# A change to a kernel

A Trainium2 kernel in raw Bass. Each change is traced through the code before it is run; then its result is given, and at the end why.

## The inputs

From the reference program:

~~~python
kernel_name = 'mk_conv_seq_d1_conv_nhwc128_f384e9'
_drawn_inputs = setup_inputs
def setup_inputs(seed: int = 0):
    np.random.seed(seed)
    _w = jnp.asarray
    def _rec_inputs():
        import jax
        import jax.numpy as jnp
        _gk = jax.random.key(seed)
        x = -0.000125 + 0.9999 * jax.random.normal(jax.random.fold_in(_gk, 1), (1, 512, 512, 128), jnp.float32)
        return x
    x = _rec_inputs()
    def _L0_conv_setup():
        import jax, jax.numpy as jnp
        import numpy as np
        B, N, D = (1, 512, 128)
        LN_EPS = 1e-05
        key = jax.random.key(seed)
        ks = jax.random.split(key, 9)
        s = 1.0 / np.sqrt(D)
        return {'pair_rep': jax.random.normal(ks[0], (B, N, N, D), dtype=jnp.float32), 'Wa': jax.random.normal(ks[1], (D, D), dtype=jnp.float32) * s, 'ba': jnp.zeros((D,), dtype=jnp.float32), 'Wb': jax.random.normal(ks[2], (D, D), dtype=jnp.float32) * s, 'bb': jnp.zeros((D,), dtype=jnp.float32), 'Wg': jax.random.normal(ks[3], (D, D), dtype=jnp.float32) * s, 'bg': jnp.zeros((D,), dtype=jnp.float32), 'Wo': jax.random.normal(ks[4], (D, D), dtype=jnp.float32) * s, 'bo': jnp.zeros((D,), dtype=jnp.float32), 'gamma': jnp.ones((D,), dtype=jnp.float32), 'beta': jnp.zeros((D,), dtype=jnp.float32)}
    _L0_conv_all = _L0_conv_setup()
    _L0_conv_in = {k: v for k, v in _L0_conv_all.items() if k in ('Wa', 'ba', 'Wb', 'bb', 'Wg', 'bg', 'Wo', 'bo', 'gamma', 'beta', )}
    del _L0_conv_all
    return {
        "x": x,
        "L0_conv_Wa": _L0_conv_in["Wa"],
        "L0_conv_ba": _L0_conv_in["ba"],
        "L0_conv_Wb": _L0_conv_in["Wb"],
        "L0_conv_bb": _L0_conv_in["bb"],
        "L0_conv_Wg": _L0_conv_in["Wg"],
        "L0_conv_bg": _L0_conv_in["bg"],
        "L0_conv_Wo": _L0_conv_in["Wo"],
        "L0_conv_bo": _L0_conv_in["bo"],
        "L0_conv_gamma": _L0_conv_in["gamma"],
        "L0_conv_beta": _L0_conv_in["beta"],
    }
def setup_inputs(seed=0):
    import zlib
    import numpy as np
    out = dict(_drawn_inputs(seed))
    spreads = {'L0_conv_ba': (0.0, 0.1),
     'L0_conv_bb': (0.0, 0.1),
     'L0_conv_bg': (0.0, 0.1),
     'L0_conv_bo': (0.0, 0.8),
     'L0_conv_gamma': (1.0, 0.2),
     'L0_conv_beta': (0.0, 0.1)}
    factors = {}
    for name, (base, spread) in spreads.items():
        noise = np.random.default_rng([zlib.crc32(name.encode()), seed]).standard_normal(out[name].shape)
        drawn = base * np.exp(spread * noise) if base else spread * noise
        out[name] = jnp.asarray(drawn.astype(out[name].dtype))
    for name, factor in factors.items():
        out[name] = (out[name] * factor).astype(out[name].dtype)
    return out
~~~

## The kernel

This version passes the check below. Parts that the changes do not touch are left out, as marked.

~~~python
from contextlib import ExitStack
import numpy as np
import concourse.bass as bass
from concourse import mybir
from concourse.alu_op_type import AluOpType as ALU
F32 = mybir.dt.float32
F32R = mybir.dt.float32r
I32 = mybir.dt.int32
BF16 = mybir.dt.bfloat16
ACT = mybir.ActivationFunctionType
P = 128
N = 512
ROW_TILES = N // P
COL_BLOCK = 64
COL_BLOCKS = N // COL_BLOCK
UNITS = COL_BLOCKS * ROW_TILES
CHUNK_COLS = 16
QUARTERS = COL_BLOCK // CHUNK_COLS
CHUNK = CHUNK_COLS * P
CHUNKS = N * N // CHUNK
# ... lines 21 to 24 left out
EPS = 1e-5
class FinishConstants:
    LOADS = 9
    def __init__(self, nc, ctx):
        sb = lambda name, shape, dt=F32: ctx.enter_context(nc.sbuf_tensor(name, shape, dt))
        self.w_g = sb("w_g", [P, P])
        self.w_o = sb("w_o", [P, P])
        self.ident = sb("ident", [P, P])
        self.bias_g = sb("bias_g", [P, 1])
        self.gamma_b = sb("gamma_b", [P, P])
        self.beta_b = sb("beta_b", [P, P])
        self.ones3 = sb("ones3", [3, P], BF16)
        self.bo_split = sb("bo_split", [3, N], BF16)
        self.bo_rest = sb("bo_rest", [3, N])
        self.bo_part = sb("bo_part", [3, 3, N], BF16)
        self.bo_sum = sb("bo_sum", [3, N])
def project(nc, xT, Wa, Wb, ba, bb, ab_scratch, c, Wg, Wo, bg, bo, gamma, beta):
    PSUM_SLOTS = 4
    GCOLS = 4
    STEPS = COL_BLOCK // GCOLS
    QSTEPS = STEPS // QUARTERS
    with ExitStack() as ctx:
        sb = lambda name, shape, dt=F32: ctx.enter_context(nc.sbuf_tensor(name, shape, dt))
        sem = lambda name: ctx.enter_context(nc.semaphore(name))
        w_ab = sb("w_ab", [P, 2 * P])
        bias_ab = sb("bias_ab", [P, 2 * P])
        x_tile = sb("x_tile", [P, QUARTERS, CHUNK_COLS, P])
        stage = sb("stage", [P, 2, 2 * P, COL_BLOCK])
        ps = ctx.enter_context(nc.psum_tensor("ps_ab", [P, PSUM_SLOTS, GCOLS, 2 * P], F32))
        weights_in = sem("p1_weights_in")
        bias_in = sem("p1_bias_in")
        x_in = [sem(f"p1_x_in{q}") for q in range(QUARTERS)]
        products = sem("p1_products")
        staged = sem("p1_staged")
        stored = [sem(f"p1_stored{s}") for s in range(2)]
        consts_in = sem("consts_in")
        setup = sem("consts_setup")
        identity_ready = sem("identity_ready")
        bo_chain = sem("bo_chain")
        block = ctx.enter_context(nc.Block())
        @block.sync
        def _(sp):
            sp.dma_start(w_ab[:, 0:P], Wa).then_inc(weights_in, 16)
            sp.dma_start(w_ab[:, P:2 * P], Wb).then_inc(weights_in, 16)
            sp.dma_start(bias_ab[:, 0:P], ba[None, :].to_broadcast([P, P])).then_inc(bias_in, 16)
            sp.dma_start(bias_ab[:, P:2 * P], bb[None, :].to_broadcast([P, P])).then_inc(bias_in, 16)
            def store(cb, jt, unit):
                sp.wait_ge(staged, STEPS * (unit + 1))
                for ab in range(2):
                    sp.dma_start(
                        ab_scratch[:, ab, cb, jt, :, :].rearrange("g p f -> p g f"),
                        stage[:, jt % 2, ab * P:(ab + 1) * P, :].rearrange("p (g c) i -> p g (c i)", c=GROUP),
                    ).then_inc(stored[jt % 2], 16)
            def unit_step(cb, jt, first):
                unit = cb * ROW_TILES + jt
                for q in range(QUARTERS):
                    if not first:
                        sp.wait_ge(products, STEPS * (unit - 1) + QSTEPS * (q + 1))
                    sp.dma_start(x_tile[:, q, :, :].rearrange("p a b -> p (a b)"),
                                 xT[cb * QUARTERS + (jt * (N // CHUNK_COLS) + q), :, :]).then_inc(x_in[q], 16)
                if not first:
                    if jt:
                        store(cb, jt - 1, unit - 1)
                    else:
                        store(cb - 1, ROW_TILES - 1, unit - 1)
            for jt in range(ROW_TILES):
                unit_step(0, jt, jt == 0)
            with sp.Fori(1, COL_BLOCKS) as cb:
                for jt in range(ROW_TILES):
                    unit_step(cb, jt, False)
            store(COL_BLOCKS - 1, ROW_TILES - 1, UNITS - 1)
            for s in range(2):
                sp.wait_ge(stored[s], 16 * UNITS)
        @block.tensor
        def _(pe):
            pe.wait_ge(weights_in, 32)
            def unit_step(unit, primed):
                for q in range(QUARTERS):
                    pe.wait_ge(x_in[q], 16 * (unit + 1))
                    for g in range(QSTEPS):
                        step = unit * STEPS + (q * QSTEPS + g)
                        if primed or q:
                            pe.wait_ge(staged, step - (PSUM_SLOTS - 1))
                        for i in range(GCOLS):
                            last = nc.tensor.matmul(ps[:, g, i, :], x_tile[:, q, g * GCOLS + i, :], w_ab[:, :],
                                                    start=i % 2 == 0, stop=True, skip_group_check=True)
                        last.then_inc(products, 1)
            for jt in range(ROW_TILES):
                unit_step(jt, jt > 0)
            with pe.Fori(1, COL_BLOCKS) as cb:
                for jt in range(ROW_TILES):
                    unit_step(cb * ROW_TILES + jt, True)
        @block.scalar
        def _(act):
            act.dma_start(c.w_g[:, :], Wg).then_inc(consts_in, 16)
            act.dma_start(c.w_o[:, :], Wo).then_inc(consts_in, 16)
            act.dma_start(c.bias_g[:, :], bg[:, None]).then_inc(consts_in, 16)
            act.dma_start(c.gamma_b[:, :], gamma[None, :].to_broadcast([P, P])).then_inc(consts_in, 16)
            act.dma_start(c.beta_b[:, :], beta[None, :].to_broadcast([P, P])).then_inc(consts_in, 16)
            for t in range(N // P):
                act.dma_start(c.bo_rest[:, t * P:(t + 1) * P],
                              bo[None, :].to_broadcast([3, P])).then_inc(consts_in, 16)
            act.wait_ge(consts_in, 16 * c.LOADS)
        @block.gpsimd
        def _(pool):
            nc.gpsimd.memset(c.ident[:, :], 0.0).then_inc(setup, 1)
            nc.gpsimd.memset(c.ones3[:, :], 1.0).then_inc(setup, 1)
# ... lines 132 to 140 stand in the diff
            def unit_step(unit, jt, primed):
                if primed:
                    dve.wait_ge(stored[jt % 2], 16 * (unit - jt % 2))
                for s in range(STEPS):
                    dve.wait_ge(products, unit * STEPS + (s + 1))
                    nc.vector.tensor_tensor(
                        stage[:, jt % 2, :, s * GCOLS:(s + 1) * GCOLS],
                        ps[:, s % PSUM_SLOTS, :, :].rearrange("p i c -> p c i"),
                        bias_ab[:, :].unsqueeze(2).to_broadcast([P, 2 * P, GCOLS]), ALU.add).then_inc(staged, 1)
            def split_bo():
                dve.wait_ge(consts_in, 16 * c.LOADS)
                dve.wait_ge(identity_ready, 1)
                for i in range(3):
                    nc.vector.tensor_copy(c.bo_part[:, i, :], c.bo_rest[:, :]).then_inc(bo_chain, 1)
                    dve.wait_ge(bo_chain, 3 * i + 1)
                    nc.vector.tensor_tensor(c.bo_rest[:, :], c.bo_rest[:, :], c.bo_part[:, i, :],
                                            ALU.subtract).then_inc(bo_chain, 1)
                    if i == 0:
                        nc.vector.tensor_scalar(c.bo_sum[:, :], c.bo_part[:, 0, :], c.ident[0:3, 0:1], None,
                                                ALU.mult).then_inc(bo_chain, 1)
                    else:
                        nc.vector.scalar_tensor_tensor(c.bo_sum[:, :], c.bo_part[:, i, :], c.ident[0:3, i:i + 1],
                                                       c.bo_sum[:, :], ALU.mult, ALU.add).then_inc(bo_chain, 1)
                    dve.wait_ge(bo_chain, 3 * i + 3)
                nc.vector.tensor_copy(c.bo_split[:, :], c.bo_sum[:, :]).then_inc(bo_chain, 1)
            for jt in range(ROW_TILES):
                unit_step(jt, jt, jt >= 2)
            split_bo()
            with dve.Fori(1, COL_BLOCKS) as cb:
                for jt in range(ROW_TILES):
                    unit_step(cb * ROW_TILES + jt, jt, True)
def contract(nc, ab_scratch, u_scratch):
    FIRST_LOADS = [slice(0, 1), slice(1, 2), slice(2, 4)]
    with ExitStack() as ctx:
        sb = lambda name, shape, dt=F32: ctx.enter_context(nc.sbuf_tensor(name, shape, dt))
        sem = lambda name: ctx.enter_context(nc.semaphore(name))
        group_ab = sb("group_ab", [P, 2, 2, COL_BLOCKS, ROW_TILES, GROUP, COL_BLOCK], F32R)
        high = sb("ab_high", [P, 2, 2, ROW_TILES, N], F32R)
        b_lows = sb("b_low", [P, 2, ROW_TILES, N], F32R)
        u_out = sb("u_out", [P, 2, ROW_TILES, N])
        ps = ctx.enter_context(nc.psum_tensor("ps_u", [P, 2, ROW_TILES, N], F32))
        loaded = [sem(f"p2_loaded{s}") for s in range(2)]
        first_loaded = [sem(f"p2_first_loaded{n}") for n in range(len(FIRST_LOADS))]
        highs = sem("p2_highs")
        lows = sem("p2_lows")
        products = sem("p2_products")
        evacuated = sem("p2_evacuated")
        stored = [sem(f"p2_stored{s}") for s in range(2)]
        block = ctx.enter_context(nc.Block())
        def raw(slot, ab, c):
            return group_ab[:, slot, ab, :, :, c, :]
        def by_block(rows):
            return rows.rearrange("p t (b i) -> p b t i", i=COL_BLOCK)
        @block.sync
        def _(sp):
            def load(group, slot):
                for ab in range(2):
                    sp.dma_start(
                        group_ab[:, slot, ab].rearrange("p b t c i -> p (b t) (c i)").bitcast(F32),
                        ab_scratch[group, ab].rearrange("b t p f -> p (b t) f")).then_inc(loaded[slot], 16)
            def store(group, c):
                channel = group * GROUP + c
                sp.wait_ge(evacuated, channel + 1)
                for kt in range(ROW_TILES):
                    sp.dma_start(
                        u_scratch[channel, :, kt * P:(kt + 1) * P, :].rearrange("t k r -> k t r"),
                        u_out[:, c % 2, kt, :].rearrange("p (t r) -> p t r", r=P)).then_inc(stored[c % 2], 16)
            def group_step(group, slot, more):
                for c in range(GROUP):
                    store(group, c)
                if more:
                    sp.wait_ge(products, GROUP * (group + 1))
                    load(group + 2, slot)
            for n, channels in enumerate(FIRST_LOADS):
                for ab in range(2):
                    sp.dma_start(
                        group_ab[:, 0, ab, :, :, channels, :].rearrange("p b t c i -> p (b t) (c i)").bitcast(F32),
                        ab_scratch[0, ab].rearrange("b t p (c i) -> p (b t) c i", c=GROUP)[
                            :, :, channels, :].rearrange("p u c i -> p u (c i)")).then_inc(first_loaded[n], 16)
            load(1, 1)
            with sp.Fori(0, GROUPS // 2 - 1) as it:
                for slot in range(2):
                    group_step(it * 2 + slot, slot, True)
            for slot in range(2):
                group_step(GROUPS - 2 + slot, slot, False)
            for s in range(2):
                sp.wait_ge(stored[s], 16 * ROW_TILES * P // 2)
        @block.scalar
        def _(act):
            def cut_high(group, slot, c, primed):
                if isinstance(group, int) and group == 0:
                    for n, channels in enumerate(FIRST_LOADS):
                        if channels.start == c:
                            act.wait_ge(first_loaded[n], 32)
                elif c == 0:
                    act.wait_ge(loaded[slot], 16 * group + 16 * slot)
                if primed:
                    act.wait_ge(products, group * GROUP + (c - 1))
                for ab in range(2):
                    nc.scalar.activation(by_block(high[:, c % 2, ab]), raw(slot, ab, c).bitcast(F32),
                                         ACT.Copy).then_inc(highs, 1)
            def evacuate(group, c, primed):
                act.wait_ge(products, group * GROUP + (c + 1))
                if primed:
                    act.wait_ge(stored[c % 2], 16 * ROW_TILES // 2 * (group * GROUP + c - c % 2))
                nc.scalar.activation(u_out[:, c % 2, :, :], ps[:, c % 2, :, :], ACT.Copy).then_inc(evacuated, 1)
            def group_step(group, slot, first, last):
                for c in range(GROUP):
                    evacuate(group, c, not (first and c < 2))
                    if c < 2:
                        cut_high(group, slot, c + 2, True)
                    elif not last:
                        cut_high(group + 1, 1 - slot, c - 2, True)
            cut_high(0, 0, 0, False)
            cut_high(0, 0, 1, False)
            for slot in range(2):
                group_step(slot, slot, slot == 0, False)
            with act.Fori(1, GROUPS // 2 - 1) as it:
                for slot in range(2):
                    group_step(it * 2 + slot, slot, False, False)
            for slot in range(2):
                group_step(GROUPS - 2 + slot, slot, False, slot == 1)
        @block.vector
        def _(dve):
            with dve.Fori(0, GROUPS // 2) as it:
                for slot in range(2):
                    for c in range(GROUP):
                        channel = it * (2 * GROUP) + (slot * GROUP + c)
                        for ab in range(2):
                            dve.wait_ge(highs, channel * 2 + (ab + 1))
                            low = by_block(b_lows[:, c % 2]) if ab else raw(slot, 0, c)
                            nc.vector.tensor_tensor(low, raw(slot, ab, c).bitcast(F32),
                                                    by_block(high[:, c % 2, ab]).bitcast(F32), ALU.subtract).then_inc(lows, 1)
        @block.tensor
        def _(pe):
            def channel_step(group, slot, c, primed):
                channel = group * GROUP + c
                pe.wait_ge(lows, channel * 2 + 2)
                if primed:
                    pe.wait_ge(evacuated, channel - 1)
                for kt in range(ROW_TILES):
                    columns = slice(kt * P, (kt + 1) * P)
                    for jt in range(ROW_TILES):
                        a_high = high[:, c % 2, 0, jt, :]
                        a_low = group_ab[:, slot, 0, :, jt, c, :]
                        b_high = high[:, c % 2, 1, jt, columns]
                        b_low = b_lows[:, c % 2, jt, columns]
                        acc = ps[:, c % 2, kt, :]
                        nc.tensor.matmul(acc, b_high, a_high, start=jt == 0, stop=False)
                        nc.tensor.matmul(acc, b_high, a_low, start=False, stop=False)
                        last = nc.tensor.matmul(acc, b_low, a_high, start=False, stop=jt == ROW_TILES - 1)
                last.then_inc(products, 1)
            for slot in range(2):
                for c in range(GROUP):
                    channel_step(slot, slot, c, slot > 0 or c >= 2)
            with pe.Fori(1, GROUPS // 2) as it:
                for slot in range(2):
# ... lines 298 to 319 stand in the diff
        x_t = sb("x_t", [P, RING, SUBS, N])
# ... lines 321 to 336 stand in the diff
        u_in = [sem(f"p3_u_in{s}") for s in range(RING)]
        gate_sums = sem("p3_gate_sums")
# ... lines 339 to 350 stand in the diff
            return lap + (k + by) // BODY, (k + by) % BODY
        def at_least(lap, k, bound):
            return not isinstance(lap, int) or lap * BODY + k >= bound
        def exists(lap, k, ahead):
            return not isinstance(lap, int) or lap * BODY + k + ahead < STEPS
        def run_steps(engine, body):
            for k in range(BODY):
                body(0, k)
            with engine.Fori(1, LOOPS) as lap:
                for k in range(BODY):
                    body(lap, k)
            for k in range(STEPS - LOOPS * BODY):
                body(LOOPS, k)
        def o_step(k):
            return o_t[:, k // SUBS, k % SUBS * TILES:(k % SUBS + 1) * TILES, :]
        @block.sync
        def _(sp):
            def load(chunk, slot):
                sp.dma_start(x_t[:, slot].rearrange("p a b -> p (a b)"), xT[chunk]).then_inc(x_in[slot], 16)
# ... lines 370 to 377 stand in the diff
                load(chunk + RING, slot)
            for chunk in range(RING):
# ... lines 380 to 391 stand in the diff
        def _(pe):
            def gate_product(lap, k):
                step = lap * BODY + k
                if k % SUBS == 0:
                    pe.wait_ge(x_in[k // SUBS], lap * 16 + 16)
                if at_least(lap, k, 2):
                    pe.wait_ge(gateds, step - 1)
                nc.tensor.matmul(ps_g[:, k % 2, :], c.w_g[:, :], x_t[:, k // SUBS, k % SUBS, :],
                                 start=True, stop=True).then_inc(gate_sums, 1)
            def output(lap, k):
                step = lap * BODY + k
                bank = k % BANKS
                if at_least(lap, k, BANKS):
                    pe.wait_ge(normed, step - (BANKS - 1))
                pe.wait_ge(gateds, step + 1)
                rows = [slice(t * P, (t + 1) * P) for t in range(TILES)]
                for t in range(TILES):
                    nc.tensor.matmul(ps_o[:, bank, t, :], x_t[:, k // SUBS, k % SUBS, rows[t]], c.ident[:, :],
                                     is_transpose=True, start=t == 0, stop=False, skip_group_check=True)
                nc.tensor.matmul(ps_o[:, bank].rearrange("p t c -> p (t c)"), c.ones3[:, :], c.bo_split[:, :],
                                 start=False, stop=False, skip_group_check=True)
                for t in range(TILES):
                    last = nc.tensor.matmul(ps_o[:, bank, t, :], gated[:, k % SUBS, rows[t]], c.w_o[:, :],
                                            start=False, stop=True, skip_group_check=True)
                last.then_inc(outputs, 1)
            def body(lap, k):
                output(lap, k)
                if exists(lap, k, AHEAD):
                    gate_product(*moved(lap, k, AHEAD))
            for k in range(AHEAD):
                gate_product(0, k)
            run_steps(pe, body)
        @block.scalar
        def _(act):
            def sigmoid(lap, k):
                step = lap * BODY + k
                act.wait_ge(gate_sums, step + 1)
                nc.scalar.activation(ps_g[:, k % 2, :], ps_g[:, k % 2, :], ACT.Sigmoid,
                                     bias=c.bias_g[:, 0:1]).then_inc(gates, 1)
            def normalise(lap, k):
                batch = k // BATCH
                if k % BATCH == 0:
                    act.wait_ge(shifts, lap * BATCHES + (batch + 1))
                if k % SUBS == 0 and at_least(lap, k, BODY):
                    act.wait_ge(stored[k // SUBS], lap * 16)
# ... lines 437 to 444 stand in the diff
                    normalise(*moved(lap, k, -NORM_LAG))
                if exists(lap, k, AHEAD):
                    sigmoid(*moved(lap, k, AHEAD))
            for k in range(AHEAD):
                sigmoid(0, k)
            run_steps(act, body)
            for step in range(STEPS - NORM_LAG, STEPS):
                normalise(*moved(0, step, 0))
        @block.vector
        def _(dve):
            def gating(lap, k):
                step = lap * BODY + k
                slot, sub = k // SUBS, k % SUBS
                if sub == 0:
                    dve.wait_ge(u_in[slot], lap * 16 + 16)
                dve.wait_ge(gates, step + 1)
                if at_least(lap, k, SUBS):
                    dve.wait_ge(outputs, step - (SUBS - 1))
                nc.vector.tensor_tensor(gated[:, sub, :], ps_g[:, k % 2, :], u_t[:, slot, sub, :],
                                        ALU.mult).then_inc(gateds, 1)
# ... lines 465 to 616 stand in the diff
    u_values = u_store[:, 0:N * N]
    ctx = ExitStack()
    with ctx:
        c = FinishConstants(nc, ctx)
        project(nc, xT, Wa, Wb, ba, bb, ab_scratch, c, Wg, Wo, bg, bo, gamma, beta)
        contract(nc, ab_scratch, u_values.rearrange("c (t k r) -> c t k r", t=ROW_TILES, k=N))
        finish(nc, xT, c, u_values.rearrange("c (m f) -> c m f", m=CHUNKS), out)
_NAMES = ["L0_conv_Wa", "L0_conv_ba", "L0_conv_Wb", "L0_conv_bb", "L0_conv_Wg", "L0_conv_bg",
          "L0_conv_Wo", "L0_conv_bo", "L0_conv_gamma", "L0_conv_beta"]
def kernel(**inputs):
    import concourse.bacc as bacc
    from concourse.bass_utils import run_bass_kernel_spmd
    nc = bacc.Bacc("TRN2", target_bir_lowering=False, num_devices=1)
    x = np.asarray(inputs["x"])[0]
    blocks = N // CHUNK_COLS
    x = x.reshape(ROW_TILES, P, blocks, CHUNK_COLS, P).transpose(0, 2, 4, 3, 1)
    arrays = {"in_xT": np.ascontiguousarray(x).reshape(CHUNKS, P, CHUNK)}
    for name in _NAMES:
        arrays["in_" + name] = np.ascontiguousarray(inputs[name])
    args = [nc.dram_tensor(n, a.shape, mybir.dt.from_np(a.dtype), kind="ExternalInput").ap()
            for n, a in arrays.items()]
    out = nc.dram_tensor("out_dram", (CHUNKS, P, CHUNK), F32, kind="ExternalOutput").ap()
    build(nc, *args, out)
    r = run_bass_kernel_spmd(nc, [arrays], core_ids=[0])
    got = np.asarray(r.results[0]["out_dram"]).reshape(ROW_TILES, blocks, P, CHUNK_COLS, P)
    return np.ascontiguousarray(got.transpose(0, 2, 1, 3, 4)).reshape(1, N, N, P)
~~~

## The check

Each version is built for the chip and then run in the instruction-level simulator with its race detector on. The run must end, and the outputs must be finite and agree with the reference within bounds. A version can fail by a data race, a semaphore race, a deadlock, NaN or inf, wrong values, a read of memory that it has not written, or a refusal by the build. The simulator fills memory that was never written with NaN and refuses most reads of bytes that still belong to an earlier tile. The race detector takes semaphore waits and drains, with what follows from them, as order. Queue order serves between TensorE's matmuls and transposes, except in the row-tile case below; on another engine it does not order a compute instruction's write after an earlier compute instruction's read, whatever the distance. It also counts as data races, when nothing orders them, two engines on one PSUM bank and 32-partition quadrant, reads included; two matmuls from different row tiles of one tiling mode into one bank and quadrant; and two Pool instructions in which different Q7 cores both read or both write the same 16 partitions, the cores being counted from each operand's start partition. A wait on an engine's compute instruction covers its earlier compute instructions. Most reads of SBUF or PSUM bytes last written under another tensor's name are refused, padding included.

## Change 1, to the kernel above

~~~diff
--- before.py
+++ after.py
@@ -132,9 +132,6 @@
             pool.wait_ge(setup, 2)
             nc.gpsimd.affine_select(out=c.ident[:, :], in_=c.ident[:, :], compare_op=ALU.not_equal, fill=1.0,
                                     base=0, pattern=[[-1, P]], channel_multiplier=1).then_inc(identity_ready, 1)
-            pool.wait_ge(consts_in, 16 * c.LOADS)
-            nc.gpsimd.tensor_scalar(c.gamma_b[:, :], c.gamma_b[:, :], 2.0, None, ALU.mult).then_inc(setup, 1)
-            pool.wait_ge(setup, 3)
         @block.vector
         def _(dve):
             dve.wait_ge(bias_in, 32)
@@ -298,22 +295,21 @@
                     for c in range(GROUP):
                         channel_step(it * 2 + slot, slot, c, True)
 def finish(nc, xT, c, u_scratch, out):
-    RING = 3
+    RING = 5
     TILES = 4
     SUBS = CHUNK_COLS // TILES
     STEPS = CHUNKS * SUBS
     BODY = RING * SUBS
     LOOPS = STEPS // BODY
-    BANKS = 6
+    BANKS = 5
     AHEAD = 2
-    BETA_SPLIT = 3
-    BATCH = 3
+    BATCH = 2
     BATCH_TILES = BATCH * TILES
     BATCHES = BODY // BATCH
     ROOT_ROUNDS = 3
     ROOT_SEED = float(0x5F3759DF)
-    CHAIN = 8 + 3 * ROOT_ROUNDS - 1
-    NORM_LAG, GAMMA_LAG, BETA_LAG = 5, 6, 7
+    CHAIN = 2 + 3 * ROOT_ROUNDS
+    NORM_LAG = 4
     with ExitStack() as ctx:
         sb = lambda name, shape, dt=F32: ctx.enter_context(nc.sbuf_tensor(name, shape, dt))
         sem = lambda name: ctx.enter_context(nc.semaphore(name))
@@ -321,16 +317,10 @@
         u_t = sb("u_t", [P, RING, SUBS, N])
         o_t = sb("o_t", [P, RING, CHUNK_COLS, P])
         gated = sb("gated", [P, SUBS, N])
-        stats = sb("stats", [P, BATCHES, BATCH_TILES, 6])
-        sums = sb("sums", [P, BATCHES, BATCH_TILES, 2])
-        diff = sb("diff", [P, BATCHES, BATCH_TILES])
-        sqdiff = sb("sqdiff", [P, BATCHES, BATCH_TILES])
-        var_part = sb("var_part", [P, BATCHES, BATCH_TILES])
-        var = sb("var", [P, BATCHES, BATCH_TILES])
-        scale = sb("scale", [P, BATCHES, ROOT_ROUNDS + 1, BATCH_TILES])
-        root = sb("root", [P, BATCHES, ROOT_ROUNDS, BATCH_TILES])
-        residual = sb("residual", [P, BATCHES, ROOT_ROUNDS, BATCH_TILES])
-        shift = sb("shift", [P, BATCHES, BATCH_TILES])
+        stats = sb("stats", [P, 2, BATCH_TILES, 6])
+        scale = sb("scale", [P, 2, ROOT_ROUNDS + 1, BATCH_TILES])
+        shift = sb("shift", [P, 2, BATCH_TILES])
+        ps_small = ctx.enter_context(nc.psum_tensor("ps_small", [P, 2, 5, BATCH_TILES], F32))
         ps_g = ctx.enter_context(nc.psum_tensor("ps_g", [P, 2, N], F32))
         ps_o = ctx.enter_context(nc.psum_tensor("ps_o", [P, BANKS, TILES, P], F32))
         x_in = [sem(f"p3_x_in{s}") for s in range(RING)]
@@ -339,12 +329,13 @@
         gates = sem("p3_gates")
         gateds = sem("p3_gateds")
         outputs = sem("p3_outputs")
+        measured = sem("p3_measured")
+        moments = sem("p3_moments")
         chain = sem("p3_chain")
         shifts = sem("p3_shifts")
         normed = sem("p3_normed")
         scaled = sem("p3_scaled")
-        finished_pool = sem("p3_finished_pool")
-        finished_dve = sem("p3_finished_dve")
+        finished = sem("p3_finished")
         stored = [sem(f"p3_stored{s}") for s in range(RING)]
         block = ctx.enter_context(nc.Block())
         def moved(lap, k, by):
@@ -370,8 +361,7 @@
                 sp.dma_start(u_t[:, slot].rearrange("p a b -> p (a b)"),
                              u_scratch[:, chunk, :]).then_inc(u_in[slot], 16)
             def store(chunk, slot):
-                sp.wait_ge(finished_pool, SUBS * (chunk + 1))
-                sp.wait_ge(finished_dve, SUBS * (chunk + 1))
+                sp.wait_ge(finished, chunk + 1)
                 sp.dma_start(out[chunk], o_t[:, slot].rearrange("p a b -> p (a b)")).then_inc(stored[slot], 16)
             def reload(chunk, slot):
                 sp.wait_ge(outputs, SUBS * (chunk + 1))
@@ -380,12 +370,14 @@
                 load(chunk, chunk)
             reload(0, 0)
             reload(1, 1)
-            with sp.Fori(0, (CHUNKS - 5) // RING) as lap:
+            with sp.Fori(0, (CHUNKS - RING - 2) // RING) as lap:
                 for slot in range(RING):
                     store(lap * RING + slot, slot)
                     reload(lap * RING + (slot + 2), (slot + 2) % RING)
-            for chunk in range(CHUNKS - 5, CHUNKS):
+            for chunk in range((CHUNKS - RING - 2) // RING * RING, CHUNKS):
                 store(chunk, chunk % RING)
+                if chunk + 2 + RING < CHUNKS:
+                    reload(chunk + 2, (chunk + 2) % RING)
             for slot in range(RING):
                 sp.wait_ge(stored[slot], 16 * len(range(slot, CHUNKS, RING)))
         @block.tensor
@@ -437,8 +429,8 @@
                 for t in range(TILES):
                     i = k % BATCH * TILES + t
                     last = nc.scalar.activation(o_step(k)[:, t, :], ps_o[:, k % BANKS, t, :], ACT.Identity,
-                                                scale=scale[:, batch, ROOT_ROUNDS, i:i + 1],
-                                                bias=shift[:, batch, i:i + 1])
+                                                scale=scale[:, batch % 2, ROOT_ROUNDS, i:i + 1],
+                                                bias=shift[:, batch % 2, i:i + 1])
                 last.then_inc(normed, 1)
             def body(lap, k):
                 if at_least(lap, k, NORM_LAG):
@@ -465,152 +457,123 @@
             def statistics(lap, k, t):
                 if t == 0:
                     dve.wait_ge(outputs, lap * BODY + (k + 1))
-                return nc.vector.bn_stats(stats[:, k // BATCH, k % BATCH * TILES + t, :], ps_o[:, k % BANKS, t, :])
-            def on_chain(lap, batch, count):
-                dve.wait_ge(chain, lap * (CHAIN * BATCHES) + (CHAIN * batch + count))
-            def differences(lap, b):
+                nc.vector.bn_stats(stats[:, k // BATCH % 2, k % BATCH * TILES + t, :],
+                                   ps_o[:, k % BANKS, t, :]).then_inc(measured, 1)
+            def moment(lap, k, t):
+                dve.wait_ge(measured, lap * (BODY * TILES) + (k * TILES + t + 1))
+                i = k % BATCH * TILES + t
+                nc.vector.bn_aggr(ps_small[:, k // BATCH % 2, 0:2, i],
+                                  stats[:, k // BATCH % 2, i, :]).then_inc(moments, 1)
+            def small(b):
+                mean, var, v, product, correction = (ps_small[:, b % 2, n, :] for n in range(5))
+                return mean, var, v, product, correction
+            def on_chain(lap, b, count):
+                dve.wait_ge(chain, lap * (CHAIN * BATCHES) + (CHAIN * b + count))
+            def variance(lap, b):
+                _, var, v, _, _ = small(b)
+                dve.wait_ge(moments, lap * (BODY * TILES) + (b + 1) * BATCH_TILES)
+                nc.vector.tensor_scalar(v, var, EPS, None, ALU.add).then_inc(chain, 1)
+            def root_seed(lap, b):
+                _, _, v, _, _ = small(b)
                 on_chain(lap, b, 1)
-                nc.vector.tensor_tensor(diff[:, b], stats[:, b, :, 1], stats[:, b, :, 4],
-                                        ALU.subtract).then_inc(chain, 1)
-                nc.vector.tensor_tensor(sums[:, b], stats[:, b, :, 1:3], stats[:, b, :, 4:6],
-                                        ALU.add).then_inc(chain, 1)
-            def squares(lap, b):
-                on_chain(lap, b, 3)
-                nc.vector.tensor_tensor(sqdiff[:, b], diff[:, b], diff[:, b], ALU.mult).then_inc(chain, 1)
-                nc.vector.tensor_scalar(var_part[:, b], sums[:, b, :, 1], 4.0 / P, 4 * EPS,
+                nc.vector.tensor_scalar(scale[:, b % 2, 0, :].bitcast(I32), v.bitcast(I32), -0.5, ROOT_SEED,
                                         ALU.mult, ALU.add).then_inc(chain, 1)
-            def variance(lap, b):
-                on_chain(lap, b, 5)
-                nc.vector.tensor_tensor(var[:, b], var_part[:, b], sqdiff[:, b], ALU.add).then_inc(chain, 1)
-            def root_seed(lap, b):
-                on_chain(lap, b, 6)
-                nc.vector.tensor_scalar(scale[:, b, 0, :].bitcast(I32), var[:, b].bitcast(I32), -0.5, ROOT_SEED,
-                                        ALU.mult, ALU.add).then_inc(chain, 1)
-            def root_start(lap, b):
-                on_chain(lap, b, 7)
-                nc.vector.tensor_tensor(root[:, b, 0, :], var[:, b], scale[:, b, 0, :], ALU.mult).then_inc(chain, 1)
-            def root_residual(lap, b, n):
-                on_chain(lap, b, 8 + 3 * n)
-                nc.vector.scalar_tensor_tensor(residual[:, b, n, :], root[:, b, n, :], -0.5, scale[:, b, n, :],
+            def root_product(lap, b, n):
+                _, _, v, product, _ = small(b)
+                on_chain(lap, b, 2 + 3 * n)
+                nc.vector.tensor_tensor(product, v, scale[:, b % 2, n, :], ALU.mult).then_inc(chain, 1)
+            def root_correction(lap, b, n):
+                _, _, _, product, correction = small(b)
+                on_chain(lap, b, 3 + 3 * n)
+                nc.vector.scalar_tensor_tensor(correction, product, -0.5, scale[:, b % 2, n, :],
                                                ALU.mult, ALU.mult).then_inc(chain, 1)
             def root_update(lap, b, n):
-                on_chain(lap, b, 9 + 3 * n)
-                nc.vector.scalar_tensor_tensor(scale[:, b, n + 1, :], residual[:, b, n, :], 1.5, scale[:, b, n, :],
+                _, _, _, _, correction = small(b)
+                on_chain(lap, b, 4 + 3 * n)
+                nc.vector.scalar_tensor_tensor(scale[:, b % 2, n + 1, :], correction, 1.5, scale[:, b % 2, n, :],
                                                ALU.add, ALU.mult).then_inc(chain, 1)
-                if n + 1 < ROOT_ROUNDS:
-                    nc.vector.scalar_tensor_tensor(root[:, b, n + 1, :], residual[:, b, n, :], 1.5, root[:, b, n, :],
-                                                   ALU.add, ALU.mult).then_inc(chain, 1)
             def mean_shift(lap, b):
+                mean, _, _, _, _ = small(b)
                 on_chain(lap, b, CHAIN)
-                nc.vector.scalar_tensor_tensor(shift[:, b], sums[:, b, :, 0], -0.5, scale[:, b, ROOT_ROUNDS, :],
+                nc.vector.scalar_tensor_tensor(shift[:, b % 2], mean, -1.0, scale[:, b % 2, ROOT_ROUNDS, :],
                                                ALU.mult, ALU.mult).then_inc(shifts, 1)
-            def add_beta(lap, k):
-                dve.wait_ge(scaled, lap * BODY + (k + 1))
-                tiles = o_step(k)[:, BETA_SPLIT:TILES, :]
-                nc.vector.tensor_tensor(tiles, tiles,
-                                        c.beta_b[:, :].unsqueeze(1).to_broadcast([P, TILES - BETA_SPLIT, P]),
-                                        ALU.add).then_inc(finished_dve, 1)
             def gating_ahead(lap, k):
                 if exists(lap, k, AHEAD):
                     gating(*moved(lap, k, AHEAD))
-            def beta_behind(lap, k):
-                if at_least(lap, k, BETA_LAG):
-                    add_beta(*moved(lap, k, -BETA_LAG))
             def body(lap, k):
+                b = k // BATCH
                 old_lap, old_k = moved(lap, k, -BATCH)
                 old = old_k // BATCH
-                small = at_least(lap, k, BATCH)
+                behind = at_least(lap, k, BATCH)
                 if k % BATCH == 0:
                     statistics(lap, k, 0)
-                    if small:
-                        root_start(old_lap, old)
+                    if behind:
+                        root_product(old_lap, old, 0)
                     statistics(lap, k, 1)
-                    if small:
-                        root_residual(old_lap, old, 0)
+                    if behind:
+                        root_correction(old_lap, old, 0)
+                    moment(lap, k, 0)
                     statistics(lap, k, 2)
-                    if small:
+                    if behind:
                         root_update(old_lap, old, 0)
+                    moment(lap, k, 1)
                     statistics(lap, k, 3)
-                    if small:
-                        root_residual(old_lap, old, 1)
+                    if behind:
+                        root_product(old_lap, old, 1)
+                    moment(lap, k, 2)
                     gating_ahead(lap, k)
-                    if small:
+                    if behind:
+                        root_correction(old_lap, old, 1)
+                    moment(lap, k, 3)
+                    if behind:
                         root_update(old_lap, old, 1)
-                    beta_behind(lap, k)
-                    if small:
-                        root_residual(old_lap, old, 2)
-                elif k % BATCH == 1:
+                else:
+                    if behind:
+                        root_product(old_lap, old, 2)
                     statistics(lap, k, 0)
-                    if small:
+                    if behind:
+                        root_correction(old_lap, old, 2)
+                    statistics(lap, k, 1)
+                    if behind:
                         root_update(old_lap, old, 2)
-                    statistics(lap, k, 1)
-                    if small:
+                    moment(lap, k, 0)
+                    statistics(lap, k, 2)
+                    if behind:
                         mean_shift(old_lap, old)
-                    statistics(lap, k, 2)
+                    moment(lap, k, 1)
                     statistics(lap, k, 3)
+                    moment(lap, k, 2)
                     gating_ahead(lap, k)
-                    beta_behind(lap, k)
-                else:
-                    for t in range(TILES):
-                        last = statistics(lap, k, t)
-                    last.then_inc(chain, 1)
-                    gating_ahead(lap, k)
-                    differences(lap, k // BATCH)
-                    beta_behind(lap, k)
-                    squares(lap, k // BATCH)
-                    variance(lap, k // BATCH)
-                    root_seed(lap, k // BATCH)
+                    moment(lap, k, 3)
+                    variance(lap, b)
+                    root_seed(lap, b)
             for k in range(AHEAD):
                 gating(0, k)
-            for k in range(BODY):
-                body(0, k)
-            with dve.Fori(1, LOOPS) as lap:
-                for k in range(BODY):
-                    body(lap, k)
-            for k in range(STEPS - LOOPS * BODY - 1):
-                body(LOOPS, k)
+            run_steps(dve, body)
             lap, k = moved(0, STEPS - 1, 0)
-            b = k // BATCH
-            old_lap, old_k = moved(lap, k, -BATCH)
-            root_update(old_lap, old_k // BATCH, 2)
-            mean_shift(old_lap, old_k // BATCH)
-            for t in range(TILES):
-                last = statistics(lap, k, t)
-            last.then_inc(chain, 1)
-            beta_behind(lap, k)
-            differences(lap, b)
-            squares(lap, b)
-            variance(lap, b)
-            root_seed(lap, b)
-            root_start(lap, b)
             for n in range(ROOT_ROUNDS):
-                root_residual(lap, b, n)
-                root_update(lap, b, n)
-            mean_shift(lap, b)
-            for step in range(STEPS - BETA_LAG, STEPS):
-                add_beta(*moved(0, step, 0))
+                root_product(lap, k // BATCH, n)
+                root_correction(lap, k // BATCH, n)
+                root_update(lap, k // BATCH, n)
+            mean_shift(lap, k // BATCH)
         @block.gpsimd
         def _(pool):
-            def times_gamma(lap, k):
-                pool.wait_ge(normed, lap * BODY + (k + 1))
-                nc.gpsimd.tensor_tensor(o_step(k), o_step(k), c.gamma_b[:, :].unsqueeze(1).to_broadcast([P, TILES, P]),
+            def affine(lap, k):
+                slot = k // SUBS
+                tiles = o_t[:, slot, :, :]
+                pool.wait_ge(normed, lap * BODY + (slot + 1) * SUBS)
+                nc.gpsimd.tensor_tensor(tiles, tiles, c.gamma_b[:, :].unsqueeze(1).to_broadcast([P, CHUNK_COLS, P]),
                                         ALU.mult).then_inc(scaled, 1)
-            def add_beta(lap, k):
-                pool.wait_ge(scaled, lap * BODY + (k + 1))
-                tiles = o_step(k)[:, 0:BETA_SPLIT, :]
-                nc.gpsimd.tensor_tensor(tiles, tiles, c.beta_b[:, :].unsqueeze(1).to_broadcast([P, BETA_SPLIT, P]),
-                                        ALU.add).then_inc(finished_pool, 1)
-            def body(lap, k):
-                if at_least(lap, k, GAMMA_LAG):
-                    times_gamma(*moved(lap, k, -GAMMA_LAG))
-                if at_least(lap, k, BETA_LAG):
-                    add_beta(*moved(lap, k, -BETA_LAG))
-            run_steps(pool, body)
-            times_gamma(*moved(0, STEPS - GAMMA_LAG, 0))
-            for step in range(STEPS - BETA_LAG, STEPS):
-                if step + BETA_LAG - GAMMA_LAG + 1 < STEPS:
-                    times_gamma(*moved(0, step + BETA_LAG - GAMMA_LAG + 1, 0))
-                add_beta(*moved(0, step, 0))
+                pool.wait_ge(scaled, lap * RING + (slot + 1))
+                nc.gpsimd.tensor_tensor(tiles, tiles, c.beta_b[:, :].unsqueeze(1).to_broadcast([P, CHUNK_COLS, P]),
+                                        ALU.add).then_inc(finished, 1)
+            for slot in range(RING):
+                affine(0, slot * SUBS)
+            with pool.Fori(1, LOOPS) as lap:
+                for slot in range(RING):
+                    affine(lap, slot * SUBS)
+            for slot in range(CHUNKS - LOOPS * RING):
+                affine(LOOPS, slot * SUBS)
 def build(nc, xT, Wa, ba, Wb, bb, Wg, bg, Wo, bo, gamma, beta, out):
     ab_scratch = nc.dram_tensor("ab_scratch", [GROUPS, 2, COL_BLOCKS, ROW_TILES, P, RUN], F32, kind="Internal").ap()
     u_store = nc.dram_tensor("u_scratch", [P, N * N + PAD], F32, kind="Internal").ap()
~~~

### Trace

1. The hunks in order:
   - The Pool part of `project` loses its `consts_in` wait, the doubling of `gamma_b` and the `setup` 3 wait.
   - Constants become RING 5, BANKS 5, BATCH 2, CHAIN 11, NORM_LAG 4. BETA_SPLIT, GAMMA_LAG and BETA_LAG go.
   - The statistics buffers shrink to two parities, and `ps_small` is a new PSUM tensor.
   - Semaphores `measured`, `moments` and `finished` replace the two `finished_*`.
   - The SP store and reload loop and its tail change.
   - ACT indexes `scale` and `shift` by `batch % 2`.
   - The DVE chain uses `bn_aggr`, and Pool works on whole chunks.

2. Derived numbers: CHUNKS = 262144/2048 = 128, SUBS = 4, STEPS = 512, BODY = 20, LOOPS = 25, with 12 steps left over, and BATCHES = 10. `k % 2`, `k % 5` and `k % 4` all divide 20, and 10 batches per lap is even, so the indices agree across laps.

3. Does dropping the Pool wait expose `gamma_b`? It is loaded by ACT, which ends with `act.wait_ge(consts_in, 16 * c.LOADS)`; Pool reads it in a block two blocks later. `w_g` already reaches PE by that same route, and PE never waits on `consts_in`. DVE still waits `identity_ready`. The doubling belonged to the old arithmetic: `var` was 4(var+eps), so the scale was halved. The new `v` is var+eps, with shift -1.0*mean*scale, so the undoubled gamma is correct.

4. Space. The three rings take 3*40960 bytes, `gated` 8192, the constants about 11 KiB: about 140 KiB, below 208. In PSUM, `ps_small` is 2*5*8*4 = 320 bytes, `ps_g` two banks, `ps_o` five: eight banks if `ps_small` takes a whole one. Placement of a 320-byte tensor ahead of `ps_g` is the allocator's; the printed lines do not show it. The chosen BANKS = 5 fits a whole-bank placement exactly. This remains a residual risk.

5. Operand legality. `root_product` has `v` in PSUM and `scale` in SBUF; correction, update and `mean_shift` likewise have one PSUM tensor each. The Trainium skill's PSUM page allows VectorE one PSUM tensor input and 4-byte writes; every `ps_small` write is F32. Only DVE touches `ps_small`.

6. SP. Chunks 0..4 load first; `reload(0,0)` and `reload(1,1)` load 5 and 6. The loop runs (128-7)//5 = 24 laps: it stores 0..119 and reloads 2..121, loading 7..126. The tail starts at 120; chunk 120 has 127 < 128, so `reload(122, 2)` loads 127 into slot 2 = 127 % 5. Chunk 121 gives 128, so nothing more. The final `stored` waits are 26, 26, 26, 25, 25 times 16, matching the stores. A reload waits `outputs` through the chunk's last step, which follows both PE reads of `x_t` and the gating read of `u_t`.

7. Pool. `affine` waits `normed` at lap*20+(slot+1)*4, multiplies, waits `scaled` lap*5+slot+1, adds, and increments `finished`. The tail handles 128-125 = 3 slots at lap 25. Both operations span all 128 partitions at the same start, so each core stays on its own. `store` waits `finished` chunk+1, the count of additions.

8. Chain counts. Variance makes 1, seed 2, product 3+3n, correction 4+3n, update 5+3n; the last is 11 = CHAIN. Each wait (1, 2+3n, 3+3n, 4+3n, 11) names exactly its producer. Batch b's rounds run in bodies 2b+2 and 2b+3, and `variance(b+1)` is at the end of 2b+3, so the increments stay in batch order. For lap 1, k = 0, `moved` gives lap 0, k = 18, batch 9: base 99, as it should be. The last batch: `moved(0, 511, 0)` is (25, 11), batch 5, whose variance and seed were issued in body 11; the three rounds and the shift follow.

9. `measured` and `moments`. Each statistic adds one; `moment` waits lap*80+4k+t+1. In body k even, `moment(k,3)` stands after `statistics(k,3)`; odd bodies too. `variance` waits lap*80+8(b+1), all eight tiles.

10. Can DVE overwrite a parity still being read? `stats` of batch b follows the aggregates of b-2, already waited by `variance(b-2)`. `v`, product and correction are covered by chain waits. The mean row is the doubtful one: `mean_shift(b-2)` reads it in body 2b-1 and increments only `shifts`, which DVE never waits. The next writer is `moment(2b,0)`. Between them, `statistics(2b-1,3)` is issued after the shift, and `moment(2b-1,3)` waits for that statistic's `measured` count. A wait on a compute instruction covers earlier compute instructions on that engine, so the read is ordered.

11. Across engines: `root_update(b,2)` writes `scale[par,3]` and `mean_shift(b)` writes `shift[par]` in body 2b+3, while ACT last read them for steps 2b-4 and 2b-3. Before the update, `statistics(2b+3,0)` waits `outputs` 2b+4. PE's output for step 2b+3 waited `normed` ≥ (2b+3)-4 = 2b-1, so normalisation through 2b-2 has ended. The first reuse, b = 2, is step 7, past the primed bound 5.

12. PSUM banks. Step s reuses the bank of s-5, and `normed` ≥ s-4 means its normalisation is over. That normalisation waited `shifts`, issued after the DVE statistics of that bank, so PE, DVE and ACT are kept apart. `ps_g` keeps its two-bank protocol with `gateds` and `gates`.

13. Deadlock? `mean_shift(b)` needs output 2b+3, which needs normalise 2b-2 (batch b-1, shift in DVE body 2b+1) and gating 2b+3 (DVE body 2b+1). Gating 2b+4, earlier in DVE order, needs the sigmoid in ACT body 2b+2, after normalise 2b-2: available. Its gate product needs output 2b+2, which needs normalise 2b-3. Output 2b+5 needs normalise 2b, enabled by the shift in DVE body 2b+3. Every dependence points back. For `o_t`, normalise of chunk c+5 waits store c; SP before that store needs only outputs of chunk c+1. No cycle.

14. Arithmetic: the seed, then y*(1.5-0.5*v*y*y) three times, is the reciprocal root; `bn_aggr` is taken to give mean and variance over 128 channels from the six statistics. Values should agree.

15. The riskiest new access is the rewrite of the mean row and the `scale` parity; `moment(2b-1,3)`'s `measured` wait and PE's `normed` wait close them. Only the placement of the 320-byte `ps_small` stays unseen. The forecast is that the version passes.

Verdict before the run: it passes the check (chance of passing: 84 in 100).

### Result

The version failed with a data race.

~~~text
RaceCondition: Single-core race (core 0)
WRITE(scale) without proper synchronization with prior op READ(scale) which is Activation instruction #2934, but this WRITE is only synchronized with Activation instructions through #2933.
Prior Instruction I-4412 : ACT Activation out=[dt.float32@o_t_set+3584:[[10240, 128], [1, 128]]] in=[dt.float32@ps_o_set+1024:[[2560, 128], [1, 128]], dt.float32@shift_set+12:[[16, 128], [1, 1]], dt.float32@scale_set+60:[[64, 128], [1, 1]], 0] func=ActivationFunctionType.Identity 
Current Instruction I-6358 : DVE TensorScalarPtr wait:S[p3_chain]>=2815 out=[dt.float32@scale_set+56:[[64, 128], [1, 8]]] in=[dt.float32@ps_small_set+72:[[80, 128], [1, 8]], 1.5, dt.float32@scale_set+48:[[64, 128], [1, 8]]] op0=AluOpType.add reverse0=False op1=AluOpType.mult reverse1=False apply_transpose=False is_tensor_scalar_addr=False is_scalar_tensor_tensor=True is_tensor_tensor_scan=False negate_second_output=False  update:S[p3_chain]++1
~~~

## Trying a fix

The write at `scale_set+56` is `scale[:, 1, 3, :]`. Its chain wait 2815 = 25*110 + 55 + 10 is `root_update` of lap 25, batch 5, n = 2: the last batch, 255, after `run_steps`. The read at +60 with `o_t_set+3584` is slot 7, step 507, batch 253. Step 11 gets its order from `statistics(2b+3,0)`, but no body 513 exists. DVE's last `outputs` wait is 512; PE's output 511 waited `normed` >= 507, covering steps through 506 only. The change set this off by reducing `scale` and `shift` to two parities. The repair needs DVE to wait `normed` >= 508 = `STEPS - 2 * BATCH` before the final update. One wait ahead of the tail loop also covers step 507's read of `shift`, which the tail's `mean_shift` rewrites.

~~~diff
--- before.py
+++ after.py
@@ -552,4 +552,5 @@
             run_steps(dve, body)
             lap, k = moved(0, STEPS - 1, 0)
+            dve.wait_ge(normed, STEPS - 2 * BATCH)
             for n in range(ROOT_ROUNDS):
                 root_product(lap, k // BATCH, n)
~~~

The wait counts all normalisations through step 507, so both tail rewrites follow batch 253's reads. It cannot deadlock: ACT normalises 507 in body 511, using the batch 253 shift issued in DVE body 509. Later `normed` increments follow the counted ones on ACT. No space or other count changes. Earlier batches keep their `outputs` waits; a numerical fault seen only after the run ends is the main remaining risk. Chance of passing: 92 in 100.

The patched version passed the check.

The run confirms that waiting for `normed` 508 removes the race and leaves the outputs within bounds; the patched version was not run on a chip. It cures the fault. It also holds back the last batch's earlier rounds, which need no such wait; just before the `root_update` with n = 2 would do. The cause's "is slot 7" is false: 3584 is slot 1, tile 12, where k is 7.

## Why change 1 failed

The deciding rule, from the check and the Trainium skill's architecture overview, is that engines are ordered only by semaphores and what follows from them; the `on_chain` waits order DVE only with itself. Before the change, `scale` and `shift` had one buffer for each of the four batches of a 12-step lap. The last batch's predecessor in its buffer ended at step 500, and output 511 had waited for `normed` 506, which covered it.

On a chip ACT could therefore read batch 255's scale for step 507. The nine-operation chain may make that rare; this was not run.

The trace in hindsight. Step 11 went wrong. It places the update "in body 2b+3" for every batch and tests only b = 2, the first reuse. Step 8 had already noted that for the last batch "the three rounds and the shift follow", but no step looked for a cross-engine wait there. Putting in b = 255 gives a body 513 that does not exist, and the bound is then one normalisation short. All the lines needed are printed.

Step 15 repeats the error by saying that PE's `normed` wait closes the `scale` parity. The loop-body argument in step 11 does hold, including for batch 254, whose update in body 511 needs only steps 504 and 505.

To carry over. When a change makes a buffer's reuse come sooner and that reuse is ordered only through later loop steps, recompute the covered step for the operations peeled off after the loop, since those later steps are missing there.
